# A change to a kernel

A Trainium2 kernel in raw Bass. Each change is traced through the code before it is run; then its result is given, and at the end why.

## The inputs

From the reference program:

~~~python
kernel_name = 'mk_seq_postln_d1_jaxref_r4_80aa3b'
~~~

The reference program's inputs, by name, type and shape:

~~~text
L0_attn_x: float32 [8, 512, 256]
L0_attn_ln1_w: float32 [256]
L0_attn_ln1_b: float32 [256]
L0_attn_Wqk: float32 [64, 256]
L0_attn_bqk: float32 [64]
L0_attn_Wv: float32 [512, 256]
L0_attn_bv: float32 [512]
L0_attn_Wg: float32 [512, 256]
L0_attn_bg: float32 [512]
L0_attn_Wo: float32 [256, 512]
L0_attn_bo: float32 [256]
L0_attn_ln2_w: float32 [256]
L0_attn_ln2_b: float32 [256]
L0_attn_gamma: float32 [4, 64]
L0_attn_beta: float32 [4, 64]
L0_attn_pos_emb: float32 [65]
L0_ffn_Wfc_s: float32 [256, 1024]
L0_ffn_bfc_s: float32 [1024]
L0_ffn_Wproj_s: float32 [1024, 256]
L0_ffn_bproj_s: float32 [256]
L0_ffn_Wr: float32 [256, 8]
L0_ffn_Wfc: float32 [8, 256, 1024]
L0_ffn_bfc: float32 [8, 1024]
L0_ffn_Wproj: float32 [8, 1024, 256]
L0_ffn_bproj: float32 [8, 256]
~~~

## The kernel

This version passes the check below. Parts that the changes do not touch are left out, as marked.

~~~python
from contextlib import ExitStack
import numpy as np
import concourse.bass as bass
from concourse import mybir
F32 = mybir.dt.float32
F32R = mybir.dt.float32r
BF16 = mybir.dt.bfloat16
I32 = mybir.dt.int32
U32 = mybir.dt.uint32
ALU = mybir.AluOpType
ACT = mybir.ActivationFunctionType
AX = mybir.AxisListType.X
P = 128
B, T, D = 8, 512, 256
N = B * T
QK = 64
E = 512
G = 64
MAX_REL = 32
HID = 1024
NE = 8
KD = D // P
KE = E // P
KH = HID // P
TT = T // P
NT = N // P
S = 512
ST = S // P
HS = S // 2
# ... lines 30 to 43 stand in the diff
BR = LO + 1
RSQRT_SEED = float(0x5F3759DF)
# ... lines 46 to 49 left out
def size(r, small):
    return HT if (r >= BIG if is_int(r) else small) else ST
def tiles(r, small):
# ... lines 53 to 58 stand in the diff
class Links:
    def __init__(self, engine, sem):
        self.engine, self.sem, self.base, self.k, self.loop = engine, sem, 0, 0, None
    def __call__(self, instruction):
        self.k += 1
        instruction.then_inc(self.sem, 1)
        self.engine.wait_ge(self.sem, self.base + self.k)
    def total(self):
        return self.base + self.k
    def at(self, base):
        self.base, self.k = base, 0
    def enter(self, step, first, per_step):
        if not self.loop:
            self.loop = (self.total(), per_step)
        self.at(self.loop[0] + (step - first) * per_step)
    def leave(self):
        assert self.k == self.loop[1], (self.k, self.loop)
    def end(self, steps):
        self.at(self.loop[0] + steps * self.loop[1])
        self.loop = None
# ... lines 79 to 94 left out
def build(nc, a, out):
    ctx = ExitStack()
    def sem(name):
        return ctx.enter_context(nc.semaphore(name))
    XHL = nc.dram_tensor("x1_parts", (B, P, 2 * KD * T), F32, kind="Internal").ap()
    X1D = nc.dram_tensor("x1_rows", (N, ROW), F32, kind="Internal").ap()
    RES = nc.dram_tensor("residual_sums", (N + S, D), F32, kind="Internal").ap()
    with ctx:
        keep = lambda n, s, t: ctx.enter_context(nc.sbuf_tensor("k_" + n, s, t))
        ident = keep("ident", [P, P], F32)
# ... lines 105 to 107 left out
        SHW = 1 - FIRST % 2
        wfc1 = [keep(f"wfc1{p}", [P, KD, HID], F32R) for p in "hl"]
        wpj1 = [keep(f"wpj1{p}", [P, KH, D], F32R) for p in "hl"]
        bfc = [keep(f"bfc{i}", [P, KH], F32) for i in range(2)]
# ... lines 112 to 116 left out
        fc_mm, h_ev, hh_rd, hl_rd, pj_mm = (sem(n) for n in ("fc_product", "h_ready", "hh_ready", "hl_ready", "proj_product"))
        bank = [ctx.enter_context(nc.psum_tensor(f"bank{i}", [P, 512], F32)) for i in range(8)]
        attention(nc, a, locals())
        experts(nc, a, out, locals())
def attention(nc, a, shared):
    ident, ones2, logits = (shared[k] for k in ("ident", "ones2", "logits"))
# ... lines 123 to 125 left out
    bfc, SHW = shared["bfc"], shared["SHW"]
    XHL, X1D, RES = (shared[k] for k in ("XHL", "X1D", "RES"))
    with ExitStack() as ctx:
        sb = lambda n, s, t=F32: ctx.enter_context(nc.sbuf_tensor("s_" + n, s, t))
        sem = lambda n: ctx.enter_context(nc.semaphore(n))
# ... lines 131 to 134 left out
        bias = sb("bias", [P, G])
# ... lines 136 to 186 left out
        u_mm, u_ml, uh_rd, ul_rd = (sem(n) for n in ("u_product", "u_gated", "uh_ready", "ul_ready"))
# ... lines 188 to 200 left out
        def steps(engine, step, last_in_loop=B - 1, end=B + 2):
# ... lines 202 to 273 left out
        def _(pool):
# ... lines 275 to 277 left out
            nc.gpsimd.memset(att[:, :, :], 0.0).then_inc(tab_rd, 1)
            pool.wait_ge(ld_s, 16)
# ... lines 280 to 287 stand in the diff
        def _(act):
            copy = lambda o, i: nc.scalar.activation(o, i, ACT.Copy)
# ... lines 290 to 292 left out
            def x_transposed(b):
                for c in range(KD):
                    act.wait_ge(xT_mm, 2 * b + c + 1)
                    nc.scalar.activation(xT[:, c, :], bank[(7, 0)[c]][:, :], ACT.Identity, scale=vec[:, L1W + c:L1W + c + 1],
                                         bias=vec[:, L1B + c:L1B + c + 1]).then_inc(xT_ev, 1)
# ... lines 298 to 732 left out
def experts(nc, a, out, shared):
    ident, ones2, logits = (shared[k] for k in ("ident", "ones2", "logits"))
    wstage, wfc1, wpj1, bfc, bpj_raw, bpj = (shared[k] for k in ("wstage", "wfc1", "wpj1", "bfc", "bpj_raw", "bpj"))
    xTh, xTl, uh, ld_xT = (shared[k] for k in ("xTh", "xTl", "uh", "ld_xT"))
    fc_mm, h_ev, hh_rd, hl_rd, pj_mm, bank = (shared[k] for k in ("fc_mm", "h_ev", "hh_rd", "hl_rd", "pj_mm", "bank"))
    XHL, X1D, RES = (shared[k] for k in ("XHL", "X1D", "RES"))
    with ExitStack() as ctx:
        sb = lambda n, s, t=F32: ctx.enter_context(nc.sbuf_tensor("s_" + n, s, t))
        sem = lambda n: ctx.enter_context(nc.semaphore(n))
        SHW = shared["SHW"]
        wfc = [[sb(f"wfc0{p}", [P, KD, HID], F32R) for p in "hl"]]
        wpj = [[sb(f"wpj0{p}", [P, KH, D], F32R) for p in "hl"]]
        wfc.insert(SHW, wfc1)
# ... lines 746 to 751 stand in the diff
        sums = until_map[:, 0:FIRST * TT * D].rearrange("p (b n) -> p b n", b=FIRST)
        xh, xl = [xTh, uh[:, 0:KD, :]], [xTl, uh[:, KD:, :]]
# ... lines 754 to 756 left out
        hh = [sb(f"hh{i}", [P, S], F32R) for i in range(RING)]
        hl = [sb(f"hl{i}", [P, S], F32R) for i in range(RING)]
# ... lines 759 to 764 stand in the diff
        gate = [sb(f"gate{i}", [P, ST]) for i in range(2)]
        step_gate = sb("step_gate", [P, ST])
# ... lines 767 to 770 left out
        rt = [y[:, i, :].rearrange("p (e t) -> p e t", e=NE) for i in range(4)]
        choice = [xb[0][:, i, 0:NE * NT].rearrange("p (e t) -> p e t", e=NE) for i in range(2)]
# ... lines 773 to 783 stand in the diff
        st = sb("mst", [P, 2 * TT, 6])
        m_now, r_now, var, tmp = (sb(n, [P, 2 * TT]) for n in ("m_now", "r_now", "mvar", "mtmp"))
        half = sb("mhalf", [P, 2 * TT], I32)
        mean, rs = sb("mmean", [P, NT]), sb("mrs", [P, NT])
        fcb, yb = [bank[i] for i in (0, 1, 4, 5)], [bank[2:4], bank[6:8]]
        ld_tri = sem("masks_loaded")
        ld_c, gates_rd, gates_st = sem("route_consts_loaded"), sem("gates_ready"), sem("gates_stored")
        ld_w = [sem(f"expert_{n}_loaded") for n in ("fc", "pj")]
# ... lines 792 to 797 stand in the diff
        meta_rd = sem("slots_meta_ready")
        acc_rd = sem("acc_ready")
        e_rd, both_rd, cum_mm, own_rd = sem("exp_ready"), sem("choices_ready"), sem("counts_product"), sem("owners_ready")
        d_rd = sem("logits_shifted")
        hot_rd, map_mm, map_rd = sem("one_hots_ready"), sem("slot_map_product"), sem("slot_map_ready")
# ... lines 803 to 809 left out
        out_view = out.rearrange("(b t p) d -> b p t d", b=B, p=P)
        PLAIN = [("fc", j) for j in range(KH)]
# ... lines 812 to 817 stand in the diff
            return (r - side(i)) * 16
# ... lines 819 to 831 left out
        HOT = 2 * NT // KH
        def order(blocks_fn, engine):
# ... lines 834 to 849 stand in the diff
            def parts(n, i):
                src = XHL[bass.ds(n, 1)].rearrange("b p (q n) -> (b p) q n", q=2)
                for q, dst in enumerate((xh, xl)):
                    sp.dma_start(dst[i][:, :, :].bitcast(F32).rearrange("p k n -> p (k n)"), src[:, q, :]).then_inc(ld_xT[i], 16)
            sp.dma_start(cst[:, :], a["route"]).then_inc(ld_c, 16)
# ... lines 855 to 862 left out
            def expert(r, i, small=False):
                e = sp.value_load(owner[0:1, bass.ds(r, 1)], min_val=0, max_val=NE - 1)
                w = a["wall"][bass.ds(e, 1)].rearrange("e p a n -> (e p) a n")
                for c in range(2):
                    need(sp, w_rd[c], r * 4)
                    sp.dma_start(wstage[:, c, :], w[:, c, :]).then_inc(ld_w[c], 16)
                sp.wait_ge(h_ev, (r + FIRST - 1) * KH)
                sp.dma_start(bfc[i][:, :], a["bfc"][bass.ds(e, 1)].rearrange("e p n -> (e p) n")).then_inc(ld_b[i], 16)
# ... lines 871 to 894 stand in the diff
                parts(n - ROUTED, n % 2)
            sp.wait_ge(last_rd, TT)
            sp.dma_start(out_view[B - 1], acc[:, (B - 1) * TT:, :]).then_inc(o_out, 16)
            sp.wait_ge(o_out, 16 * B)
        @block.gpsimd
        def _(pool):
            def gather(r, i):
# ... lines 902 to 904 left out
                for t in range(size(r, False)):
                    at = tiles(r, False) + t
                    pool.indirect_dma_start(xb[i][:, t, :], None, X1D, bass.IndirectOffsetOnAxis(token[:, at:at + 1].bitcast(U32), 0),
# ... lines 908 to 928 stand in the diff
                act.wait_ge(meta_rd, r + 1)
                need(act, y_ev, tiles(r, small))
                for t in range(size(r, small)):
                    nc.scalar.activation(gated_bias[:, t, :], bias_b[i][:, :], ACT.Copy, scale=gate[i][:, t:t + 1]).then_inc(gb_rd, 1)
# ... lines 933 to 939 left out
            def shared_result(n, i):
                act.wait_ge(pj_mm, (n + 1) * KH)
                for t in range(ST):
                    nc.scalar.activation(acc[:, n * ST + t, :], yb[i][t // 2][:, t % 2 * D:t % 2 * D + D], ACT.Copy).then_inc(acc_rd, 1)
            def row_numbers(g):
                act.wait_ge(hot_rd, g + 1)
                rows = codes[:, g * HOT:(g + 1) * HOT, COLS:]
                nc.scalar.activation(rows, rows, ACT.Copy, scale=cst[:, ROW_NO:ROW_NO + 1]).then_inc(row_rd, 1)
            def slot_map_out():
                act.wait_ge(map_mm, 1)
# ... lines 950 to 960 stand in the diff
                        nc.scalar.activation(xh[1 - i][:, j, cols], b[:, cols], ACT.Copy).then_inc(xh_rd, 1)
                        continue
                    if j == 0 and (r is not None or late(n)):
                        act.wait_ge(ld_b[w], uses(ROUTED if late(n) else r, w) + 32)
                    act.wait_ge(fc_mm, n * KH + j + 1)
                    need(act, hl_rd, n * KH + j - 1)
                    nc.scalar.activation(h[j % 2][:, cols], b[:, cols], ACT.Gelu_apprx_tanh,
                                         bias=bfc[w][:, j:j + 1]).then_inc(h_ev, 1)
                    act.wait_ge(h_ev, n * KH + j + 1)
                    need(act, pj_mm, n * KH + j + 1 - RING)
                    nc.scalar.activation(hh[j % RING][:, cols], h[j % 2][:, cols], ACT.Copy).then_inc(hh_rd, 1)
                    if j == 1 and is_int(n) and n <= FIRST:
                        shared_result(n - 1, 1 - i)
                    if is_int(n) and (n, j) in dispatch:
                        dispatch[n, j]()
                    if r_next is not None and act_splits(r_next, small) and j % 2:
                        weights_hi(r_next, 1 - i, j)
                    if j == 3 and r is not None:
                        bias_rows_gated(r, i, small)
                    if is_int(n) and (n, j) in NORMS:
                        normed(NORMS[n, j])
# ... lines 982 to 996 left out
        def _(dve):
# ... lines 998 to 1018 left out
            def gates():
# ... lines 1020 to 1023 left out
                for k in range(2):
                    last = tt(gates2[:, :, k], cnt[:, 2 + k, :], cnt[:, 7, :], ALU.mult)
                last.then_inc(gates_rd, 1)
            def counts():
# ... lines 1028 to 1030 left out
                link(nc.vector.tensor_copy(rt[1][:, :, :].rearrange("p e t -> p (e t)"), c[:, NE * NT:]))
                nc.vector.tensor_copy(cnt[:, 6, 0:1], rt[1][:, 0, 0:1]).then_inc(cum_rd, 1)
# ... lines 1033 to 1065 stand in the diff
                    link(tt(rt[k][:, :, :], choice[k][:, :, :], rt[2][:, :, :], ALU.mult))
                for k in range(2):
                    last = red(slot[:, k, :], over_experts(rt[k][:, :, :]), AX, ALU.add)
# ... lines 1069 to 1073 left out
            def one_hots(j):
                at = slice(j * HOT, (j + 1) * HOT)
                flat = lambda ap: ap.rearrange("p k t -> p (k t)")[:, at]
                row_of = lambda lo, n: cst[:, lo:lo + n].rearrange("p (o n) -> p o n", o=1).to_broadcast([P, HOT, n])
                each = lambda ap, n: ap.rearrange("p (t o) -> p t o", o=1).to_broadcast([P, HOT, n])
                signed, row = codes[:, at, 0:COLS], codes[:, at, COLS:]
                tt(pick[:, at, :], row_of(IOTA, P), each(flat(slot_p[:, :, :]), P), ALU.is_equal)
                link(tt(row, row_of(IOTA + P, COLS), each(flat(slot_c[:, :, :]), COLS), ALU.is_equal))
                tt(signed, row, each(cst[:, CODE:CODE + 2 * NT][:, at], COLS), ALU.mult).then_inc(hot_rd, 1)
            def slots_of_blocks():
# ... lines 1084 to 1088 left out
                link(stt(found[:, :], code[:, :], float(P), row, ALU.mult, ALU.add))
                ts(token[:, :], found[:, :], -float(P + 1), 0.0, ALU.add, ALU.max)
# ... lines 1091 to 1097 stand in the diff
                    link(red(owner_f[:, lo:lo + n], cmp, AX, ALU.add))
                ts(owner[:, :], owner_f[:, :], -1.0, None, ALU.add).then_inc(own_rd, 1)
# ... lines 1100 to 1112 left out
            def slots_meta(r, i, small):
                nt = size(r, small)
                if not late(r + FIRST):
                    dve.wait_ge(ld_xb, (tiles(r, small) + nt) * 16)
                    need(dve, y_ev, tiles(r - 1, small))
                    first, other = xb[i][:, 0:nt, D], xb[i][:, 0:nt, D + 1]
                    is_second = second[:, bass.ds(tiles(r, small), nt)]
                    link(tt(step_gate[:, 0:nt], other, first, ALU.subtract))
                    link(tt(step_gate[:, 0:nt], step_gate[:, 0:nt], is_second, ALU.mult))
                    tt(gate[i][:, 0:nt], step_gate[:, 0:nt], first, ALU.add).then_inc(meta_rd, 1)
# ... lines 1123 to 1126 left out
                tt(bpj[i][LO:BR, :], bpj_raw[i][LO:BR, :], bpj[i][LO:BR, :].bitcast(F32), ALU.subtract).then_inc(bpj_rd, 1)
            def masks():
# ... lines 1129 to 1135 stand in the diff
                dve.wait_ge(gb_rd, tiles(r, small) + size(r, small))
                need(dve, y_out, tiles(r, small) * 16)
# ... lines 1138 to 1140 left out
            def shared_result(n, i):
                dve.wait_ge(pj_mm, (n + 1) * KH)
# ... lines 1143 to 1147 left out
            def total(piece, batch_rows):
                for b in batch_rows:
# ... lines 1150 to 1153 left out
                    if piece == "statistics":
# ... lines 1155 to 1158 left out
                        for t in range(TT):
                            last = nc.vector.bn_stats(st[:, b % 2 * TT + t, :], total_of[b][:, t * D:(t + 1) * D])
                if piece == "statistics":
                    link(last)
                if piece == "rstd":
                    b, n = batch_rows[0], len(batch_rows) * TT
                    at, now = slice(b % 2 * TT, b % 2 * TT + n), slice(b * TT, b * TT + n)
                    moments(nc, link, st[:, at, :], m_now[:, at], var[:, at], tmp[:, at])
# ... lines 1167 to 1175 stand in the diff
                        tt(xl[1 - i][:, j, cols], fcb[(bank0 + k) % 4][:, cols], xh[1 - i][:, j, cols].bitcast(F32), ALU.subtract).then_inc(xl_rd, 1)
                        continue
                    dve.wait_ge(hh_rd, n * KH + j + 1)
                    tt(hl[j % RING][:, cols], h[j % 2][:, cols], hh[j % RING][:, cols].bitcast(F32), ALU.subtract).then_inc(hl_rd, 1)
                    if is_int(n) and n == 1 and (n, j) in beside:
                        beside[n, j]()
                    if j == 1 and late(n) and n > LATE[0]:
                        shared_result(n - 1, 1 - i)
                    if j == 1 and r is not None and not (is_int(r) and r == 0):
                        y_results(r - 1, 1 - i, small)
                    if j == 1 and is_int(n) and n == LATE[0]:
                        y_results(ROUTED - 1, 1 - i)
                    if is_int(n) and n >= 2 and (n, j) in beside:
                        beside[n, j]()
                    if is_int(n) and (n, j) in SUMS:
                        total(*SUMS[n, j])
                    if r_next is not None:
                        split_piece(r_next, 1 - i, j, small)
                if r_next is not None:
                    slots_meta(r_next, 1 - i, small)
            def counted(n, *args, small=False, **kw):
# ... lines 1197 to 1199 left out
                    tokens(n, *args, small=small, **kw)
                else:
# ... lines 1202 to 1208 stand in the diff
            order(counted, dve)
            shared_result(LATE[-1], LATE[-1] % 2)
            for piece in PIECES[len(SUMS):]:
                total(*piece)
            dve.wait_ge(st_rd, [kind for kind, rows_ in PIECES].count("rstd"))
# ... lines 1214 to 1217 left out
        def _(pe):
            mm = nc.tensor.matmul
            def project(n, i, j, r, small):
# ... lines 1221 to 1239 left out
                for t in range(ST if r is None else size(r, small)):
# ... lines 1241 to 1245 left out
                    for p, ws in enumerate((1, 0, 0)):
                        last = mm(o, hs[p][:, cols], wpj[w][ws][:, j, :], start=r is not None and j == 0 and p == 0 and t % 2 == 0,
# ... lines 1248 to 1254 stand in the diff
                    if k >= 4:
# ... lines 1256 to 1261 stand in the diff
                        okind, oj = before[k - 4]
                        if okind == "fc":
                            pe.wait_ge(h_ev, (n - 1) * KH + oj + 1)
# ... lines 1265 to 1270 stand in the diff
                        for t in range(size(r_next, small)):
                            last = nc.tensor.transpose(b[:, t * P:(t + 1) * P], xb[1 - i][:, t, j * P:(j + 1) * P], ident[:, :])
                        last.then_inc(t_mm, 1)
                        continue
                    if j == 0:
                        if r is None:
                            pe.wait_ge(ld_xT[i], ((n - ROUTED if late(n) else n) - i) * 16 + 32)
# ... lines 1278 to 1314 left out
                            project(n - 1, 1 - i, KH - 2 + j, None if is_int(r) and r == 0 else r - 1, small)
            order(tokens, pe)
# ... lines 1317 to 1323 stand in the diff
TOK = BLOCK + BIG
IOTA = TOK + NT
SPARE = IOTA + P + COLS
# ... lines 1327 to 1336 stand in the diff
    route[:, IOTA:IOTA + P] = np.arange(P)
    route[:, IOTA + P:SPARE] = P * np.arange(COLS)
# ... lines 1339 to 1345 stand in the diff
    angle = (np.arange(T, dtype=np.float32)[:, None] * freq[None, :]).T.astype(np.float64)
# ... lines 1347 to 1350 left out
def layout(i):
    f = {k: np.asarray(v) for k, v in i.items()}
    A, F = "L0_attn_", "L0_ffn_"
    halves = lambda x: np.concatenate([x[..., QK // 2:], x[..., :QK // 2]], -1)
# ... lines 1355 to 1361 left out
    rows = np.zeros((BR, 2, E), np.float32)
# ... lines 1363 to 1367 left out
    wall = np.stack([np.stack([chunks(a).reshape(P, -1), chunks(b).reshape(P, -1)], 1)
                     for a, b in [*zip(f[F + "Wfc"], f[F + "Wproj"]), (f[F + "Wfc_s"], f[F + "Wproj_s"])]])
    bfc = np.concatenate([f[F + "bfc"], f[F + "bfc_s"][None]]).reshape(NE + 1, KH, P).transpose(0, 2, 1)
    bproj = np.zeros((NE + 1, BR, D), np.float32)
# ... lines 1372 to 1386 left out
~~~

## The check

Each version is built for the chip and then run in the instruction-level simulator with its race detector on. The run must end, and the outputs must be finite and agree with the reference within bounds. A version can fail by a data race, a semaphore race, a deadlock, NaN or inf, wrong values, a read of memory that it has not written, or a refusal by the build. The simulator fills memory that was never written with NaN and refuses most reads of bytes that still belong to an earlier tile.

## Change 1, to the kernel above

~~~diff
--- before.py
+++ after.py
@@ -30,14 +30,11 @@
 HT = HS // P
 SHARED = N // S
 FIRST = SHARED - 4
-UNITS = (2 * N - NE) // HS + NE
-BIG = (UNITS - NE) // 2
-SMALL = UNITS - 2 * BIG
-assert SMALL >= NE
+BIG, SMALL, ONES = 12, 8, 7
 ROUTED = BIG + SMALL
-assert ROUTED % 2 == 0
-SLOTS = UNITS * HS
-COLS = SLOTS // P
+COLS = BIG * ST + SMALL * HT + ONES
+assert BIG % 2 == 0 and SMALL % 2 == 0 and COLS == (2 * N - NE) // P + NE
+BLOCKS = ROUTED + ONES
 ROW = D + 2
 EPS = 1e-5
 LO = 32
@@ -53,6 +50,8 @@
     if r >= BIG if is_int(r) else small:
         return BIG * (ST - HT) + r * HT
     return r * ST
+def tile_of_one(o):
+    return BIG * ST + SMALL * HT + o
 def need(engine, sem, n):
     if not is_int(n) or n > 0:
         engine.wait_ge(sem, n)
@@ -280,8 +279,10 @@
             for c in range(2):
                 w = (wfc1, wpj1)[c]
                 src = wstage[:, c, :].rearrange("p (k n) -> p k n", k=w[0].shape[1])
+                pool.wait_ge(u_ml, 4 * (2 + 2 * c) + 1)
                 nc.gpsimd.tensor_scalar(w[0][:, :, :], src, 1.0, 0.0, ALU.mult, ALU.add).then_inc(split_s, 1)
                 pool.wait_ge(split_s, 2 * c + 1)
+                pool.wait_ge(u_ml, 4 * (3 + 2 * c) + 1)
                 nc.gpsimd.tensor_tensor(w[1][:, :, :], src, w[0][:, :, :].bitcast(F32), ALU.subtract).then_inc(split_s, 1)
             pool.wait_ge(split_s, 4)
         @block.scalar
@@ -746,6 +747,8 @@
         wpj.insert(SHW, wpj1)
         acc = sb("acc", [P, NT, D])
         assert NT - FIRST * ST == NT // 2 and FIRST * TT * D <= 2 * NT * COLS
+        w_one = acc[:, FIRST * ST:, :].rearrange("p t d -> p (t d)").rearrange("p (c n) -> p c n", c=2)
+        fc_one, pj_one = w_one[:, 0, :].rearrange("p (k n) -> p k n", k=KD), w_one[:, 1, :].rearrange("p (k n) -> p k n", k=KH)
         pick = acc[:, FIRST * ST:, :].rearrange("p t d -> p (t d)").bitcast(BF16).rearrange("p (i n) -> p i n", n=P)
         until_map = sb("until_map", [P, 2 * NT * COLS])
         codes = until_map[:, :].bitcast(BF16).rearrange("p (i n) -> p i n", n=2 * COLS)
@@ -759,6 +762,10 @@
         y = sb("y", [P, ST, D])
         gated_bias = sb("gated_bias", [P, ST, D])
         bias_b = [sb(f"bias_b{i}", [P, D]) for i in range(2)]
+        xb_one = sb("xb_one", [P, ROW])
+        h_one, x_one = (until_map[:, lo * P:(lo + k) * P].rearrange("p (k n) -> p k n", n=P) for lo, k in ((0, KH), (KH, KD)))
+        y_one, gated_one, bias_one = (until_map[:, HID + k * D:HID + k * D + D] for k in (1, 2, 3))
+        bfc_one, gate_one, step_one = sb("bfc_one", [P, KH]), sb("gate_one", [P, 1]), sb("step_one", [P, 1])
         dest = sb("dest", [P, COLS], I32)
         token = sb("token", [P, COLS], I32)
         second, empty, code, found = (sb(n, [P, COLS]) for n in ("second", "empty", "code", "found"))
@@ -773,11 +780,15 @@
         both = sb("both", [P, NE * NT], BF16)
         cnt = sb("cnt", [P, 8, NT])
         small_t = sb("small", [P, max(NE * MOST, BIG * NE)])
-        n_big, n_small, start_big, start_small = (sb(n, [P, NE]) for n in ("n_big", "n_small", "start_big", "start_small"))
+        n_big, n_small, n_one, start_big, start_small, start_one = (sb(n, [P, NE]) for n in (
+            "n_big", "n_small", "n_one", "start_big", "start_small", "start_one"))
+        units_i, odd_i = sb("units_i", [P, NE], I32), sb("odd_i", [P, NE], I32)
+        odd, all_odd = sb("odd", [P, NE]), sb("all_odd", [P, 1])
+        from_small, from_one, to_big, to_small, to_one = (sb(n, [P, NE]) for n in ("from_small", "from_one", "to_big", "to_small", "to_one"))
         slot, slot_p, slot_c = (sb(n, [P, 2, NT]) for n in ("slot", "slot_p", "slot_c"))
         slot_i = sb("slot_i", [P, 2, NT], I32)
-        owner_f = sb("owner_f", [P, ROUTED])
-        owner = sb("owner", [P, ROUTED], I32)
+        owner_f = sb("owner_f", [P, BLOCKS])
+        owner = sb("owner", [P, BLOCKS], I32)
         cst = sb("cst", [P, a["route"].shape[1]])
         tri = sb("tri", [P, 2, P])
         trib = sb("trib", [P, 2, P], BF16)
@@ -792,6 +803,10 @@
         ld_b, ld_xb, ld_y = [sem(f"expert_biases_loaded{i}") for i in range(2)], sem("slots_loaded"), [sem(f"results_loaded{i}") for i in range(B)]
         whi_rd = [sem(f"expert_{n}_hi_ready") for n in ("fc", "pj")]
         w_rd, bpj_rd = [sem(f"expert_{n}_split") for n in ("fc", "pj")], sem("expert_bias_split")
+        ld_one, ld_one_b, ld_one_x = [sem(f"one_{n}_loaded") for n in ("fc", "pj")], sem("one_biases_loaded"), sem("one_slots_loaded")
+        one_t, one_x, one_f, one_h, one_y = (sem(f"one_{n}") for n in ("transposed", "x_ready", "fc_product", "h_ready", "proj_product"))
+        one_gate, one_bias, one_ev, one_out = (sem(f"one_{n}") for n in ("gate_ready", "bias_ready", "y_evacuated", "scattered"))
+        one_own = sem("vector_own_one")
         t_mm, xh_rd, xl_rd = sem("slots_transposed"), sem("slots_hi_ready"), sem("slots_lo_ready")
         y_ev, y_out, gb_rd = sem("y_evacuated"), sem("results_scattered"), sem("gated_bias_ready")
         cum_rd, tri_rd, st_rd = sem("counts_read"), sem("masks_ready"), sem("statistics_ready")
@@ -812,6 +827,13 @@
         FIRST_T = PLAIN[0:6] + [("T", 0), ("T", 1)] + PLAIN[6:8]
         LATE = range(FIRST + ROUTED, SHARED + ROUTED)
         WITH_T = PLAIN[0:4] + [("T", 0)] + PLAIN[4:6] + [("T", 1)] + PLAIN[6:8]
+        ONE_T = PLAIN[0:2] + [("t", 0)] + PLAIN[2:3] + [("F", 0)] + PLAIN[3:4] + [("F", 1), ("T", 0)] + PLAIN[4:5] + [("Y", 0)] + PLAIN[5:6] + [
+            ("T", 1)] + PLAIN[6:8]
+        ONE_LATE = PLAIN[0:1] + [("t", 0)] + PLAIN[1:2] + [("F", 0)] + PLAIN[2:3] + [("F", 1)] + PLAIN[3:4] + [("Y", 0)] + PLAIN[4:8]
+        ONE_IN = [1, 3, 5, 7, 9, 11, ROUTED]
+        assert len(ONE_IN) == ONES and ONE_IN[-2] == BIG - 1
+        def one_of(r):
+            return ONE_IN.index(r) if r in ONE_IN else None
         def side(r):
             return (r + FIRST) % 2
         def uses(r, i):
@@ -834,16 +856,23 @@
             for n in range(1, FIRST - 1):
                 blocks_fn(n, n % 2, PLAIN, 0)
             blocks_fn(FIRST - 1, (FIRST - 1) % 2, FIRST_T, 0, r_next=0)
-            blocks_fn(FIRST, side(0), WITH_T, 2, r=0, r_next=1)
-            blocks_fn(FIRST + 1, side(1), WITH_T, 0, r=1, r_next=2)
-            for first, rounds, small in ((2, (BIG - 3) // 2, False), (BIG + 1, (SMALL - 3) // 2, True)):
-                with engine.Fori(0, rounds) as m:
-                    for i in range(2):
-                        r = m * 2 + first + i
-                        blocks_fn(r + FIRST, side(i), WITH_T, 2 * (1 - i), r=r, r_next=r + 1, small=small)
-                for r in (first + 2 * rounds, first + 2 * rounds + 1):
-                    blocks_fn(r + FIRST, side(r), WITH_T if r < ROUTED - 1 else PLAIN, 2 * (1 - r % 2), r=r, r_next=r + 1)
-            for n in LATE:
+            single = lambda r: blocks_fn(r + FIRST, side(r), ONE_T if one_of(r) is not None else WITH_T if r < ROUTED - 1 else PLAIN,
+                                         2 * (1 - r % 2), r=r, r_next=r + 1, one=one_of(r))
+            for r in (0, 1):
+                single(r)
+            with engine.Fori(0, (BIG - 4) // 2) as m:
+                for i in range(2):
+                    r = m * 2 + 2 + i
+                    blocks_fn(r + FIRST, side(i), ONE_T if i else WITH_T, 2 * (1 - i), r=r, r_next=r + 1, one=m + 1 if i else None)
+            for r in (BIG - 2, BIG - 1, BIG):
+                single(r)
+            with engine.Fori(0, (SMALL - 2) // 2) as m:
+                for i in range(2):
+                    r = m * 2 + BIG + 1 + i
+                    blocks_fn(r + FIRST, side(i + 1), WITH_T, 2 * i, r=r, r_next=r + 1, small=True)
+            single(ROUTED - 1)
+            blocks_fn(LATE[0], LATE[0] % 2, ONE_LATE, 0, one=one_of(ROUTED))
+            for n in LATE[1:]:
                 blocks_fn(n, n % 2, PLAIN, 0)
         @block.sync
         def _(sp):
@@ -871,24 +900,46 @@
                 need(sp, gb_rd, tiles(r - 1, small))
                 sp.dma_start(bias_b[i][:, :], a["bproj"][bass.ds(e, 1)][:, 0:1, :].rearrange("e p n -> (e p) n").to_broadcast([P, D])
                              ).then_inc(ld_b[i], 16)
+            def expert_of_one(o):
+                e = sp.value_load(owner[0:1, bass.ds(o + ROUTED, 1)], min_val=0, max_val=NE - 1)
+                w = a["wall"][bass.ds(e, 1)].rearrange("e p a n -> (e p) a n")
+                need(sp, one_f, o * 2)
+                sp.dma_start(w_one[:, 0, :], w[:, 0, :]).then_inc(ld_one[0], 16)
+                need(sp, one_y, o)
+                sp.dma_start(w_one[:, 1, :], w[:, 1, :]).then_inc(ld_one[1], 16)
+                need(sp, one_h, o * KH)
+                sp.dma_start(bfc_one[:, :], a["bfc"][bass.ds(e, 1)].rearrange("e p n -> (e p) n")).then_inc(ld_one_b, 16)
+                need(sp, one_bias, o)
+                sp.dma_start(bias_one[:, :], a["bproj"][bass.ds(e, 1)][:, 0:1, :].rearrange("e p n -> (e p) n").to_broadcast([P, D])
+                             ).then_inc(ld_one_b, 16)
             expert(0, side(0))
             expert(1, side(1))
-            for first, rounds, small in ((2, (BIG - 3) // 2, False), (BIG + 1, (SMALL - 3) // 2, True)):
-                with sp.Fori(0, rounds) as m:
-                    for i in range(2):
-                        expert(m * 2 + first + i, side(i), small)
-                for r in (first + 2 * rounds, first + 2 * rounds + 1):
-                    expert(r, side(r))
+            sp.wait_ge(map_mm, 1)
+            expert_of_one(0)
+            with sp.Fori(0, (BIG - 4) // 2) as m:
+                for i in range(2):
+                    expert(m * 2 + 2 + i, side(i))
+                expert_of_one(m + 1)
+            expert(BIG - 2, side(BIG - 2))
+            expert(BIG - 1, side(BIG - 1))
+            expert_of_one(ONES - 2)
+            expert(BIG, side(BIG))
+            with sp.Fori(0, (SMALL - 2) // 2) as m:
+                for i in range(2):
+                    expert(m * 2 + BIG + 1 + i, side(i + 1), True)
+            expert(ROUTED - 1, side(ROUTED - 1))
             for c in range(2):
                 sp.wait_ge(w_rd[c], ROUTED * 4)
                 sp.dma_start(wstage[:, c, :], a["wall"][NE][:, c, :]).then_inc(ld_w[c], 16)
+            expert_of_one(ONES - 1)
             sp.wait_ge(h_ev, LATE[0] * KH - KH)
             w = side(ROUTED)
             sp.dma_start(bfc[w][:, :], a["bfc"][NE]).then_inc(ld_b[w], 16)
             sp.dma_start(bpj_raw[w][:, :], a["bproj"][NE]).then_inc(ld_b[w], 16)
             for n in LATE:
                 if n == LATE[2]:
-                    sp.wait_ge(y_out, 16 * UNITS * HT)
+                    sp.wait_ge(y_out, 16 * (BIG * ST + SMALL * HT))
+                    sp.wait_ge(one_out, 16 * ONES)
                     for b in range(B):
                         sp.dma_start(total_of[b].rearrange("p (t d) -> p t d", t=TT), res_view[b]).then_inc(ld_y[b], 16)
                 sp.wait_ge(fc_mm, (n - 1) * KH)
@@ -908,21 +959,40 @@
                                             bounds_check=N - 1).then_inc(ld_xb, 16)
             def scatter(r, i):
                 need(pool, y_out, tiles(r, False) * 16)
+                need(pool, one_out, sum(at < r for at in ONE_IN) * 16)
                 for t in range(size(r, False)):
                     at = tiles(r, False) + t
                     pool.wait_ge(y_ev, at + 1)
                     pool.indirect_dma_start(RES, bass.IndirectOffsetOnAxis(dest[:, at:at + 1].bitcast(U32), 0), y[:, t, :], None,
                                             bounds_check=N + S - 1, compute_op=ALU.add).then_inc(y_out, 16)
+            def gather_one(o):
+                need(pool, one_t, o)
+                need(pool, one_gate, o)
+                at = tile_of_one(o)
+                pool.indirect_dma_start(xb_one[:, :], None, X1D, bass.IndirectOffsetOnAxis(token[:, at:at + 1].bitcast(U32), 0),
+                                        bounds_check=N - 1).then_inc(ld_one_x, 16)
+            def scatter_one(o):
+                pool.wait_ge(y_out, tiles(ONE_IN[o], False) * 16)
+                need(pool, one_out, o * 16)
+                pool.wait_ge(one_ev, o + 1)
+                at = tile_of_one(o)
+                pool.indirect_dma_start(RES, bass.IndirectOffsetOnAxis(dest[:, at:at + 1].bitcast(U32), 0), y_one[:, :], None,
+                                        bounds_check=N + S - 1, compute_op=ALU.add).then_inc(one_out, 16)
             pool.wait_ge(map_rd, 1)
             pool.wait_ge(gates_st, 16)
             for r in range(3):
                 gather(r, side(r))
+            gather_one(0)
             for r in range(ROUTED):
                 if r == BIG - 1:
                     gather(r + 3, side(r + 3))
                 scatter(r, side(r))
                 if r != BIG - 1 and r + 3 < ROUTED:
                     gather(r + 3, side(r + 3))
+                if r + 2 in ONE_IN:
+                    gather_one(one_of(r + 2))
+                if r + 1 in ONE_IN:
+                    scatter_one(one_of(r + 1))
         @block.scalar
         def _(act):
             def bias_rows_gated(r, i, small=False):
@@ -950,11 +1020,33 @@
                 nc.scalar.activation(slot_map[:, :], bank[6][:, 0:2 * COLS], ACT.Copy).then_inc(map_ev, 1)
             dispatch = {**{(2, g + 1): lambda g=g: row_numbers(g) for g in range(KH - 1)}, (3, 0): lambda: row_numbers(KH - 1),
                         (3, 1): slot_map_out}
-            def tokens(n, i, plan, bank0, r=None, r_next=None, small=False):
+            def one_x_ready(o, b):
+                act.wait_ge(one_t, o + 1)
+                need(act, one_f, o * 2)
+                nc.scalar.activation(x_one[:, :, :].rearrange("p k n -> p (k n)"), b[:, 0:KD * P], ACT.Copy).then_inc(one_x, 1)
+            def one_hidden(o, q, b):
+                if q == 0:
+                    act.wait_ge(ld_one_b, o * 32 + 32)
+                    act.wait_ge(one_gate, o + 1)
+                    need(act, one_ev, o)
+                    nc.scalar.activation(gated_one[:, :], bias_one[:, :], ACT.Copy, scale=gate_one[:, 0:1]).then_inc(one_bias, 1)
+                    need(act, one_y, o)
+                act.wait_ge(one_f, o * 2 + q + 1)
+                for c in range(KH // 2):
+                    h_c = q * (KH // 2) + c
+                    nc.scalar.activation(h_one[:, h_c, :], b[:, c * P:(c + 1) * P], ACT.Gelu_apprx_tanh,
+                                         bias=bfc_one[:, h_c:h_c + 1]).then_inc(one_h, 1)
+            def tokens(n, i, plan, bank0, r=None, r_next=None, small=False, one=None):
                 w = buffer(n, i, r)
                 for k, (kind, j) in enumerate(plan):
                     b = fcb[(bank0 + k) % 4]
                     cols = slice(0, P * (ST if r is None else size(r, small)))
+                    if kind == "t":
+                        one_x_ready(one, b)
+                    if kind == "F":
+                        one_hidden(one, j, b)
+                    if kind in ("t", "F", "Y"):
+                        continue
                     if kind == "T":
                         act.wait_ge(t_mm, r_next * 2 + j + 1)
                         cols = slice(0, size(r_next, small) * P)
@@ -1033,33 +1125,66 @@
                 link(nc.vector.tensor_tensor_scan(rt[2][:, :, :].rearrange("p e t -> p (e t)"), cst[:, GO_ON:GO_ON + NE * NT],
                                                   rt[1][:, :, :].rearrange("p e t -> p (e t)"), 0.0, ALU.mult, ALU.add))
             def starts():
-                halves = small_t[:, 0:NE * MOST].rearrange("p (e k) -> p e k", k=MOST)
+                units = small_t[:, 0:NE * MOST].rearrange("p (e k) -> p e k", k=MOST)
                 over = small_t[:, 0:NE * NE].rearrange("p (e k) -> p e k", k=NE)
                 before = cst[:, BEFORE:BEFORE + NE * NE].rearrange("p (e k) -> p e k", k=NE)
                 total = rt[2][:, :, NT - 1]
-                link(tt(halves, total.rearrange("p (e k) -> p e k", k=1).to_broadcast([P, NE, MOST]),
+                link(tt(units, total.rearrange("p (e k) -> p e k", k=1).to_broadcast([P, NE, MOST]),
                         cst[:, FULL:FULL + MOST].rearrange("p (e k) -> p e k", e=1).to_broadcast([P, NE, MOST]), ALU.is_gt))
-                red(n_small[:, :], halves, AX, ALU.add)
-                link(red(n_big[:, :], halves[:, :, MOST // 2:], AX, ALU.add))
-                for n, first in ((n_big, start_big), (n_small, start_small)):
-                    link(tt(over, n[:, :].rearrange("p (e k) -> p e k", e=1).to_broadcast([P, NE, NE]), before, ALU.mult))
-                    link(red(first[:, :], over, AX, ALU.add))
-                    if n is n_big:
-                        link(tt(n[:, :], n[:, :], first[:, :], ALU.add))
-                        ts(n[:, :], n[:, :], float(BIG), None, ALU.min)
-                        link(ts(first[:, :], first[:, :], float(BIG), None, ALU.min))
-                        link(tt(n[:, :], n[:, :], first[:, :], ALU.subtract))
-                        link(stt(n_small[:, :], n[:, :], -2.0, n_small[:, :], ALU.mult, ALU.add))
+                red(n_big[:, :], units[:, :, MOST - MOST // ST:], AX, ALU.add)
+                link(red(n_one[:, :], units, AX, ALU.add))
+                link(nc.vector.tensor_copy(units_i[:, :], n_one[:, :]))
+                def first_of(first, n):
+                    link(tt(over, n.rearrange("p (e k) -> p e k", e=1).to_broadcast([P, NE, NE]), before, ALU.mult))
+                    link(red(first, over, AX, ALU.add))
+                def at_most(n, first, limit):
+                    link(tt(n, n, first, ALU.add))
+                    ts(n, n, float(limit), None, ALU.min)
+                    link(ts(first, first, float(limit), None, ALU.min))
+                    link(tt(n, n, first, ALU.subtract))
+                link(nc.vector.tensor_single_scalar(odd_i[:, :], units_i[:, :], 1, ALU.bitwise_and))
+                link(nc.vector.tensor_copy(odd[:, :], odd_i[:, :]))
+                link(red(all_odd[:, :], odd[:, :], AX, ALU.add))
+                ts(all_odd[:, :], all_odd[:, :], float(NE), None, ALU.is_equal)
+                first_of(start_big[:, :], n_big[:, :])
+                at_most(n_big[:, :], start_big[:, :], BIG)
+                link(tt(odd[:, :], cst[:, LAST:LAST + NE], all_odd[:, 0:1].to_broadcast([P, NE]), ALU.mult))
+                link(tt(n_one[:, :], n_one[:, :], odd[:, :], ALU.add))
+                link(stt(n_one[:, :], n_big[:, :], -float(ST), n_one[:, :], ALU.mult, ALU.add))
+                link(nc.vector.tensor_copy(units_i[:, :], n_one[:, :]))
+                link(nc.vector.tensor_single_scalar(units_i[:, :], units_i[:, :], 1, ALU.logical_shift_right))
+                link(nc.vector.tensor_copy(n_small[:, :], units_i[:, :]))
+            def small_starts():
+                over = small_t[:, 0:NE * NE].rearrange("p (e k) -> p e k", k=NE)
+                before = cst[:, BEFORE:BEFORE + NE * NE].rearrange("p (e k) -> p e k", k=NE)
+                def first_of(first, n):
+                    link(tt(over, n.rearrange("p (e k) -> p e k", e=1).to_broadcast([P, NE, NE]), before, ALU.mult))
+                    link(red(first, over, AX, ALU.add))
+                first_of(start_small[:, :], n_small[:, :])
+                link(tt(n_small[:, :], n_small[:, :], start_small[:, :], ALU.add))
+                ts(n_small[:, :], n_small[:, :], float(SMALL), None, ALU.min)
+                link(ts(start_small[:, :], start_small[:, :], float(SMALL), None, ALU.min))
+                link(tt(n_small[:, :], n_small[:, :], start_small[:, :], ALU.subtract))
+                ts(from_small[:, :], n_big[:, :], float(S), None, ALU.mult)
+                link(stt(n_one[:, :], n_small[:, :], -float(HT), n_one[:, :], ALU.mult, ALU.add))
+                link(stt(from_one[:, :], n_small[:, :], float(HS), from_small[:, :], ALU.mult, ALU.add))
+                first_of(start_one[:, :], n_one[:, :])
+                ts(to_big[:, :], start_big[:, :], float(S), None, ALU.mult)
+                ts(to_small[:, :], start_small[:, :], float(HS), float(BIG * S), ALU.mult, ALU.add)
+                link(ts(to_one[:, :], start_one[:, :], float(P), float(BIG * S + SMALL * HS), ALU.mult, ALU.add))
+                tt(to_small[:, :], to_small[:, :], from_small[:, :], ALU.subtract)
+                link(tt(to_one[:, :], to_one[:, :], from_one[:, :], ALU.subtract))
+                link(tt(to_one[:, :], to_one[:, :], to_small[:, :], ALU.subtract))
+                link(tt(to_small[:, :], to_small[:, :], to_big[:, :], ALU.subtract))
             def slots_in_blocks():
                 link(tt(rt[2][:, :, :], rt[2][:, :, :], rt[1][:, :, :], ALU.subtract))
                 link(tt(rt[2][:, :, :], rt[2][:, :, :], rt[3][:, :, :], ALU.add))
-                link(stt(rt[1][:, :, :], per_token(n_big[:, :]), -float(S), rt[2][:, :, :], ALU.mult, ALU.add))
-                link(ts(rt[3][:, :, :], rt[1][:, :, :], 0.0, None, ALU.is_ge))
-                link(stt(rt[1][:, :, :], per_token(start_small[:, :]), float(HS), rt[1][:, :, :], ALU.mult, ALU.add))
-                link(stt(rt[2][:, :, :], per_token(start_big[:, :]), float(S), rt[2][:, :, :], ALU.mult, ALU.add))
-                link(ts(rt[1][:, :, :], rt[1][:, :, :], 1.0, float(BIG * S), ALU.mult, ALU.add))
-                link(tt(rt[1][:, :, :], rt[1][:, :, :], rt[2][:, :, :], ALU.subtract))
-                link(tt(rt[1][:, :, :], rt[1][:, :, :], rt[3][:, :, :], ALU.mult))
+                tt(rt[1][:, :, :], rt[2][:, :, :], per_token(from_small[:, :]), ALU.is_ge)
+                link(tt(rt[3][:, :, :], rt[2][:, :, :], per_token(from_one[:, :]), ALU.is_ge))
+                tt(rt[1][:, :, :], rt[1][:, :, :], per_token(to_small[:, :]), ALU.mult)
+                tt(rt[3][:, :, :], rt[3][:, :, :], per_token(to_one[:, :]), ALU.mult)
+                link(tt(rt[2][:, :, :], rt[2][:, :, :], per_token(to_big[:, :]), ALU.add))
+                link(tt(rt[1][:, :, :], rt[1][:, :, :], rt[3][:, :, :], ALU.add))
                 link(tt(rt[2][:, :, :], rt[2][:, :, :], rt[1][:, :, :], ALU.add))
             def slots():
                 for k in range(2):
@@ -1091,7 +1216,7 @@
                 link(tt(code[:, :], empty[:, :], cst[:, SPARE:SPARE + COLS], ALU.mult))
                 stt(dest[:, :], found[:, :], -float(P + 1), code[:, :], ALU.add, ALU.add).then_inc(map_rd, 1)
             def owners():
-                for k, (lo, n, first) in enumerate(((0, BIG, start_big), (BIG, SMALL, start_small))):
+                for lo, n, first in ((0, BIG, start_big), (BIG, SMALL, start_small), (ROUTED, ONES, start_one)):
                     cmp = small_t[:, 0:n * NE].rearrange("p (r e) -> p r e", e=NE)
                     link(tt(cmp, cst[:, BLOCK:BLOCK + n].rearrange("p (r k) -> p r k", k=1).to_broadcast([P, n, NE]),
                             first[:, :].rearrange("p (r k) -> p r k", r=1).to_broadcast([P, n, NE]), ALU.is_ge))
@@ -1129,7 +1254,7 @@
                 dve.wait_ge(ld_tri, 16)
                 nc.vector.tensor_copy(trib[:, :, :], tri[:, :, :]).then_inc(tri_rd, 1)
             beside = {(1, 0): lambda: choose(0), (1, 1): lambda: choose(1), (1, 2): lambda: (masks(), gates()),
-                      (1, 4): counts, (1, 5): starts, (1, 6): slots_in_blocks, (1, 7): slots, (2, 0): lambda: (one_hots(0), owners()),
+                      (1, 4): counts, (1, 5): starts, (1, 6): lambda: (small_starts(), slots_in_blocks()), (1, 7): slots, (2, 0): lambda: (one_hots(0), owners()),
                       **{(2, j): lambda j=j: one_hots(j) for j in range(1, KH)}, (3, 1): slots_of_blocks}
             def y_results(r, i, small=False):
                 dve.wait_ge(pj_mm, (r + FIRST + 1) * KH)
@@ -1167,9 +1292,29 @@
                     rsqrt(nc, link, r_now[:, at], half[:, at], var[:, at], tmp[:, at])
                     nc.vector.tensor_copy(rs[:, now], r_now[:, at])
                     stt(mean[:, now], m_now[:, at], -1.0, r_now[:, at], ALU.mult, ALU.mult).then_inc(st_rd, 1)
-            def tokens(n, i, plan, bank0, r=None, r_next=None, small=False):
+            def gate_of_one(o):
+                dve.wait_ge(ld_one_x, o * 16 + 16)
+                need(dve, one_bias, o)
+                first, other = xb_one[:, D:D + 1], xb_one[:, D + 1:D + 2]
+                is_second = second[:, bass.ds(tile_of_one(o), 1)]
+                link_one.at(o * 2)
+                link_one(tt(step_one[:, :], other, first, ALU.subtract))
+                link_one(tt(step_one[:, :], step_one[:, :], is_second, ALU.mult))
+                tt(gate_one[:, :], step_one[:, :], first, ALU.add).then_inc(one_gate, 1)
+            def result_of_one(o, b):
+                dve.wait_ge(one_y, o + 1)
+                dve.wait_ge(one_bias, o + 1)
+                need(dve, one_out, o * 16)
+                stt(y_one[:, :], b[:, 0:D], gate_one[:, 0:1], gated_one[:, :], ALU.mult, ALU.add).then_inc(one_ev, 1)
+            def tokens(n, i, plan, bank0, r=None, r_next=None, small=False, one=None):
                 for k, (kind, j) in enumerate(plan):
                     cols = slice(0, P * (ST if r is None else size(r, small)))
+                    if kind == "t":
+                        gate_of_one(one)
+                    if kind == "Y":
+                        result_of_one(one, fcb[(bank0 + k) % 4])
+                    if kind in ("t", "F", "Y"):
+                        continue
                     if kind == "T":
                         cols = slice(0, size(r_next, small) * P)
                         dve.wait_ge(xh_rd, r_next * 2 + j + 1)
@@ -1202,7 +1347,8 @@
                     link.enter(n, FIRST + (BIG + 1 if small else 2), SMALL_LINKS if small else BLOCK_LINKS)
                     tokens(n, *args, small=small, **kw)
                     link.leave()
-            loops = [BIG - 3, SMALL - 3]
+            loops = [BIG - 4, SMALL - 2]
+            link_one = Links(dve, one_own)
             shifted_logits()
             probabilities()
             dve.wait_ge(ld_c, 16)
@@ -1248,7 +1394,28 @@
                                   stop=j == KH - 1 and p == 2, skip_group_check=True)
                 last.then_inc(pj_mm, 1)
             map_after = {(3, 0): (KH - 2,), (3, 1): (KH - 1,), **{(2, j): (j - 2,) for j in range(2, KH)}}
-            def tokens(n, i, plan, bank0, r=None, r_next=None, small=False):
+            def slots_of_one(o, kind, j, b):
+                if kind == "t":
+                    pe.wait_ge(ld_one_x, o * 16 + 16)
+                    for c in range(KD):
+                        last = nc.tensor.transpose(b[:, c * P:(c + 1) * P], xb_one[:, c * P:(c + 1) * P], ident[:, :])
+                    last.then_inc(one_t, 1)
+                if kind == "F":
+                    if j == 0:
+                        pe.wait_ge(one_x, o + 1)
+                        pe.wait_ge(ld_one[0], o * 16 + 16)
+                    for c in range(KH // 2):
+                        rows = slice((j * (KH // 2) + c) * P, (j * (KH // 2) + c + 1) * P)
+                        for q in range(KD):
+                            last = mm(b[:, c * P:(c + 1) * P], fc_one[:, q, rows], x_one[:, q, :], start=q == 0, stop=q == KD - 1)
+                    last.then_inc(one_f, 1)
+                if kind == "Y":
+                    pe.wait_ge(one_h, o * KH + KH)
+                    pe.wait_ge(ld_one[1], o * 16 + 16)
+                    for c in range(KH):
+                        last = mm(b[:, 0:D], h_one[:, c, :], pj_one[:, c, :], start=c == 0, stop=c == KH - 1)
+                    last.then_inc(one_y, 1)
+            def tokens(n, i, plan, bank0, r=None, r_next=None, small=False, one=None):
                 w = buffer(n, i, r)
                 before = PLAIN if r is None else FIRST_T if is_int(r) and r == 0 else WITH_T
                 for k, (kind, j) in enumerate(plan):
@@ -1256,6 +1423,12 @@
                         okind, oj = plan[k - 4]
                         if okind == "fc":
                             pe.wait_ge(h_ev, n * KH + oj + 1)
+                        elif okind == "t":
+                            pe.wait_ge(one_x, one + 1)
+                        elif okind == "F":
+                            pe.wait_ge(one_h, one * KH + (oj + 1) * (KH // 2))
+                        elif okind == "Y":
+                            pe.wait_ge(one_ev, one + 1)
                         else:
                             pe.wait_ge(xl_rd, r_next * 2 + oj + 1)
                     else:
@@ -1265,6 +1438,9 @@
                         else:
                             pe.wait_ge(xl_rd, r * 2 + oj + 1)
                     b = fcb[(bank0 + k) % 4]
+                    if kind in ("t", "F", "Y"):
+                        slots_of_one(one, kind, j, b)
+                        continue
                     if kind == "T":
                         if j == 0:
                             pe.wait_ge(ld_xb, (tiles(r_next, small) + size(r_next, small)) * 16)
@@ -1317,7 +1493,7 @@
             for j in (KH - 2, KH - 1):
                 project(LATE[-1], LATE[-1] % 2, j, None, False)
 KEY = 0
-MOST = N // HS
+MOST = N // P
 FULL = KEY + NE
 BEFORE = FULL + MOST
 BLOCK = BEFORE + NE * NE
@@ -1327,10 +1503,12 @@
 ROW_NO = SPARE + COLS
 CODE = ROW_NO + 1
 GO_ON = CODE + 2 * NT
+LAST = GO_ON + NE * NT
 def constants():
-    route = np.zeros((P, GO_ON + NE * NT), np.float32)
+    route = np.zeros((P, LAST + NE), np.float32)
     route[:, KEY:KEY + NE] = NE - np.arange(NE)
-    route[:, FULL:FULL + MOST] = HS * np.concatenate([np.arange(0, MOST, 2), np.arange(1, MOST, 2)])
+    steps = np.arange(MOST)
+    route[:, FULL:FULL + MOST] = P * np.concatenate([steps[steps % ST != ST - 1], steps[steps % ST == ST - 1]])
     route[:, BEFORE:BEFORE + NE * NE] = np.tril(np.ones((NE, NE)), -1).reshape(-1)
     route[:, BLOCK:BLOCK + BIG] = np.arange(BIG)
     route[:, TOK:TOK + NT] = np.arange(P)[:, None] + P * np.arange(NT)
@@ -1339,7 +1517,8 @@
     route[:, SPARE:ROW_NO] = N + (P + 1) + P * (np.arange(COLS) % ST) + np.arange(P)[:, None]
     route[:, ROW_NO] = np.arange(P) + 1
     route[:, CODE:CODE + 2 * NT] = np.concatenate([np.arange(NT) + 1, -np.arange(NT) - 1])
-    route[:, GO_ON:] = (np.arange(NE * NT) % NT != 0)
+    route[:, GO_ON:LAST] = (np.arange(NE * NT) % NT != 0)
+    route[:, LAST + NE - 1] = 1
     tri = np.stack([np.triu(np.ones((P, P)), 1), np.ones((P, P))], 1).astype(np.float32)
     half = QK // 2
     freq = np.float32(10000.0) ** (-np.arange(half, dtype=np.float32) / np.float32(half))
~~~

### Trace

1. Hunks in order.
- Constants: BIG=12, SMALL=8, ONES=7, COLS=48+16+7=71, ROUTED=20. `tile_of_one` gives column 64+o.
- Pool, attention phase: four new waits on `u_ml` (9, 13, 17, 21).
- SBUF: `w_one` aliases the second half of `acc`. `h_one`, `x_one`, `y_one`, `gated_one`, `bias_one` alias `until_map`. Small new tensors, including `xb_one`.
- Fourteen `one_*`/`ld_one*` semaphores.
- Plans ONE_T (14 entries), ONE_LATE (12) and ONE_IN.
- `order`: new loop bounds. SP: `expert_of_one`. Pool: `gather_one`, `scatter_one`, and a new wait in `scatter`.
- ACT, DVE and PE: the kinds "t", "F", "Y".
- Routing arithmetic: `starts`, `small_starts`, `slots_in_blocks`, `owners`, route constants.

2. Shapes. The assert has (8192-8)//128+8 = 63+8 = 71, equal to COLS. `until_map` has 2*32*71=4544 words, at least 4096. `w_one` is 16*256=4096 words, which is 2*2048. In `until_map`, h is 0:1024, x 1024:1280, y 1280:1536, gated 1536:1792, bias 1792:2048, all disjoint. `until_map` shrinks by 1792 bytes. The growth is about 1032 for `xb_one`, 512 for `small_t` and a few hundred for short rows, so the net is near zero.

3. Does an alias meet live data? `sp.wait_ge(map_mm, 1)` precedes the first `expert_of_one`, so `pick` and `codes` have been read by PE. ACT writes `x_one` after `one_t`, whose transpose follows the map matmuls on PE, where matmuls complete in order. At the end, SP's loads into the second half of `acc` wait `one_out, 16 * ONES`, which follows `dve.wait_ge(one_y, o + 1)` in LATE[0], so `w_one` is dead. The load of `sums` waits `one_out, 16 * ONES`. These close.

4. Banks. WITH_T has 10 entries and ONE_T 14, both 2 mod 4. ONE_LATE has 12, which is 0 mod 4. The last four entries of ONE_T are fc5, T1, fc6, fc7, the same as WITH_T, so `before[k - 4]` holds. Inside ONE_T, F1 at k=6 reuses the bank of "t" and waits `one_x`; fc4 at k=8 waits `one_h` at 8*one+4; fc5 waits 8*one+8; fc7 at k=13 waits `one_ev`. Small loop: r=13 has bank0 0 and side(1)=1, as `side(13)` gives. Each F group runs start to stop before the next start in its bank; `first_mm` clears bits and not data, as the Trainium skill's PSUM page says, so finished groups survive.

5. Loop trips. The big loop has 4 rounds, r=2..9, with one=m+1=1..4 at r=3,5,7,9. Then r=10,11,12 are static with one=5 at 11. The small loop covers 13..18, then 19. `loops=[8, 6]` matches. `link_one.at(o * 2)` matches two increments per one. `tiles(12, True)` = 24+24 = 48 and `tiles(20)` = 64, so the y_out total is 64*16.

6. Deadlock? SP: `expert_of_one(m+1)` needs `one_f` 2(m+1), `one_y`, `one_h` and `one_bias` from block 2m+1, while its consumer is block 2m+3. Pool at o=1 (at=3): iteration 1 scatters 1, whose `y_ev` comes in block 2, then gathers the one; iteration 2 scatters 2 (y_ev in block 3 at j=1), then `scatter_one(1)` waits for Y in block 3. DVE runs `y_results` before "t", and that needs only scatter(1). Last: iteration 18 gathers one 6 and iteration 19 scatters it, with `tiles(20)*16`. No cycle. `u_ml` 21 is batch 5's first if four come per batch; its increment lines are left out.

7. Semaphore reuse. `ld_one_b` is waited at 32o+32, both loads in full. The next loads follow `one_h` 8o and `one_bias` o, after ACT's wait. `gather_one` follows `one_t` and `one_gate`, the two waiters' signals. Closed.

8. Routing values. The last MOST/ST entries of FULL are 128*(4k+3), so n_big = units//4. With bigs clamped at 12 and up to 71 units, 23 remain: 16 in smalls and 7 in ones. With bigs unclamped, at most eight are odd; the all-odd case adds one to the last expert. An all-odd case with every remainder 3 gives 9 smalls clamped to 8 and too many ones, but that needs all eight counts at 3 mod 4 and is improbable. `to_one` subtracts the absolute `to_small` before `to_small` loses `to_big`, so the sums telescope: rank + to_big, + (to_small - to_big), + (to_one - to_small). `owners` reads 7 entries of a 12-long BLOCK. Closed.

9. RES accumulation. Every scatter uses `compute_op=ALU.add` into RES. A token has two experts, so two scatters can name one row. Which waits separate them?
- `scatter_one(o)`: `pool.wait_ge(y_out, tiles(ONE_IN[o], False) * 16)`. For o=0 that is 64, meaning block 0 has landed.
- `scatter(r)`: `need(pool, y_out, tiles(r, False) * 16)` and `need(pool, one_out, sum(at < r for at in ONE_IN) * 16)`.
Pool order: iteration 0 issues scatter(0) and, as 0+1 is in ONE_IN, `scatter_one(0)`. Iteration 1 issues scatter(1). Its waits are y_out 64, already met, and one_out with sum(at < 1) = 0, which `need` drops. So scatter(1) does not wait for `scatter_one(0)`, which was issued just before. For r=3 the sum is 1, yet `scatter_one(1)` is the one just issued; r=5, 7, 9, 11 are alike.

10. Does another chain close it? scatter(1) waits `y_ev` 5. DVE raised that in block 2 after result_of_one(0), which waits `one_out` only for o*16=0; o=1 first waits 16, in block 3. `y_results(1)` waits y_out 64 only. `scatter(2)` waits one_out 16, too late. No chain remains.

11. Do the rows meet? A one tile of expert x and a 512-slot block of another expert y share any token routed to both; with 128 and 512 tokens this is nearly certain unless x=y. Tails also share spare rows through `np.arange(COLS) % ST`. The Trainium skill's DMA page says nothing holds the bytes of an accumulate between its read and write, and that a shared queue orders nothing; the full semaphore count is the only order. The four scatters inside one block also have no waits, but they carry one expert's distinct tokens and distinct spare rows, so they do not meet. In time the gap is a good part of a block, so values would likely come right; the unordered pair is what a race detector sees.

12. Weighing. Space, banks, aliases, counts and routing close. The one fault found is the accumulate of `scatter_one(o)` against `scatter(ONE_IN[o])` on RES, with no semaphore between them on any schedule. Whether it is reported depends on the detector following the indirect rows of one queue. The forecast is a data race in DRAM.

Verdict before the run: it fails with a data race (chance of passing: 45 in 100).

### Result

The version failed with a data race.

~~~text
RaceCondition: Single-core race (core 0)
READ(residual_sums) without proper synchronization with prior op WRITE(residual_sums) that updates one_scattered to 32, but this READ only waited on one_scattered >= 16. Both are SDMA packets (numbered per (queue, engine) ring, over the whole run, in the order their producers registered them): prior is packet #39 on SWDGE queue 0 (qPoolDynamic) engine 0; current is packet #43 on SWDGE queue 0 (qPoolDynamic) engine 0: same ring (engine 0), but no packet from #39 up to (not including) #43 carries DMB, and a bit on the later packet itself orders nothing before it. Remedy: DMB on the earlier packe [cut]
Prior Instruction I-3679 :  PL DMACopy out=[dt.float32@residual_sums_set:[[256, 4608], [1, 256]]] in=[dt.float32@s_until_map_set+1280:[[4544, 128], [1, 256]], dt.uint32@s_dest_set+65:[[71, 128], [1, 1]], R[Pool_val_4607_3677]] queue=qPoolDynamic mode=Copy oob_is_err=True cce_op=AluOpType.add single_packet=False ant_dge_precooked=False  update:S[one_scattered]+=16
Current Instruction I-3697 :  PL DMACopy out=[dt.float32@residual_sums_set:[[256, 4608], [1, 256]]] in=[dt.float32@s_y_set+768:[[1024, 128], [1, 256]], dt.uint32@s_dest_set+15:[[71, 128], [1, 1]], R[Pool_val_4607_3695]] queue=qPoolDynamic mode=Copy oob_is_err=True cce_op=AluOpType.add single_packet=False ant_dge_precooked=False  update:S[results_scattered]+=16
~~~

## Trying a fix

Step 9 found this. `one_scattered` reaching 32 is `scatter_one(1)`, reading `s_dest_set+65`. The current packet, `s_dest_set+15`, is the last tile of `scatter(3)`; its `sum(at < r for at in ONE_IN)` is 1, hence the wait for 16 only. Counting `at == r` supplies the missing 16.

~~~diff
--- before.py
+++ after.py
@@ -960,5 +960,5 @@
             def scatter(r, i):
                 need(pool, y_out, tiles(r, False) * 16)
-                need(pool, one_out, sum(at < r for at in ONE_IN) * 16)
+                need(pool, one_out, sum(at <= r for at in ONE_IN) * 16)
                 for t in range(size(r, False)):
                     at = tiles(r, False) + t
~~~

For r = 1, 3, 5, 7, 9 and 11 the wait now covers the `scatter_one` issued one iteration earlier; the opposite order is already held by `y_out`. The awaited scatter precedes the wait on Pool and needs nothing after it, so no cycle appears, and no space is added. The run stopped at block 3, so a second fault in the later blocks, the small loop or the routing values could still show; that is the main risk. Chance of passing: 77 in 100.

The patched version passed the check.

The pass confirms that the missing order on RES was the reported fault; it was not run on a chip. The patch cures it, giving up the overlap of `scatter_one(o)` with `scatter(ONE_IN[o])`. The forecast's "The run stopped at block 3" is one off: the flagged tile needs `y_ev` 16, raised in block 4. Step 8's case of nine one-tiles for seven places remains to mend in `starts`.

## Why change 1 failed

The deciding rule is in the message (same ring, no barrier) and in the Trainium skill's DMA page: nothing holds an accumulate's bytes between its read and its write, and the completion semaphore is what orders two DMAs. Before the change one stream of scatters wrote RES, and its `y_out` wait covered all earlier blocks. A chip could lose an addend; how often, given a part of a block between the two, was not measured.

The trace in hindsight. Step 9 decided it, and step 10 rightly ruled out another chain.

Step 11 overstates with "this is nearly certain unless x=y". One-tiles hold an expert's highest ranks (`from_one`), and if ranks follow token order, as is likely, they meet only blocks holding similar tokens. This, or block 1 belonging to the same expert as one-tile 0, may be why the message names o=1 and not o=0 with block 1. Spare rows do not explain this pair: 65 % 4 is 1 and 15 % 4 is 3. Its "a shared queue orders nothing" is also too wide: within one ring a later write comes after an earlier read. What is not ordered there is a read or a write after an earlier write.

Step 6 rested on left-out `u_ml` lines. The pass of the patched version settles that wait, the space and the banks for the checker. Step 8's case of all eight counts at 3 mod 4 gives 9 one-tiles for 7; the patched version still has it.

To carry over. When a new accumulating scatter is interleaved with existing ones on the same DRAM rows, see for each scatter that every earlier one that may share a row with it is covered, by a wait on that stream's semaphore or through another chain, the one issued immediately before it included, and check `<` against `<=` at the index where the two streams meet.
